# A change to a kernel

A Trainium2 kernel in raw Bass. Each change is traced through the code before it is run; then its result is given, and at the end why.

## The inputs

From the reference program:

~~~python
kernel_name = 'mk_recurrent_d1_jaxref_r4_1ce301'
~~~

The reference program's inputs, by name, type and shape:

~~~text
L0_attn_x: float32 [2, 2048, 256]
L0_attn_W_qkv: float32 [768, 256]
L0_attn_W_proj: float32 [256, 256]
L0_attn_b_proj: float32 [256]
L0_attn_ln_gamma: float32 [256]
L0_attn_ln_beta: float32 [256]
L0_attn_spatial_centers: float32 [256, 2]
L0_ffn_wqkv: float32 [2, 256, 1536]
L0_ffn_q_scale: float32 [2, 64]
L0_ffn_k_scale: float32 [2, 64]
L0_ffn_wo: float32 [2, 512, 256]
L0_ffn_ln_g: float32 [2, 256]
L0_ffn_ln_b: float32 [2, 256]
L0_ffn_w1: float32 [2, 256, 1364]
L0_ffn_b1: float32 [2, 1364]
L0_ffn_w2: float32 [2, 682, 256]
L0_ffn_b2: float32 [2, 256]
~~~

## The kernel

This version passes the check below. Parts that the changes do not touch are left out, as marked.

~~~python
from contextlib import ExitStack
import numpy as np
import concourse.bass as bass
from concourse import mybir
ACT = mybir.ActivationFunctionType
ALU = mybir.AluOpType
AX = mybir.AxisListType
F32 = mybir.dt.float32
F32R = mybir.dt.float32r
BF16 = mybir.dt.bfloat16
I32 = mybir.dt.int32
B, N, D = 2, 2048, 256
NT = N // 128
H, HD = 16, 16
# ... lines 15 to 17 left out
HT = 6
HREM = HID - 5 * 128
DEPTH = 2
# ... lines 21 to 23 left out
class Line:
    def __init__(self, sem):
        self.new_sem, self.ops, self.sem = sem, [], None
    def phase(self, name):
        self.before = self.last() if self.sem is not None else None
        self.sem, self.n = self.new_sem(name), 0
    def do(self, fn, *waits):
        self.n += 1
        self.ops.append((waits, fn, self.sem, 1))
        return (self.sem, self.n)
    def plain(self, fn):
        self.ops.append(((), fn, None, 0))
    def last(self):
        return (self.sem, self.n) if self.n else self.before
    def hold(self, *waits):
        self.ops.append((waits, None, None, 0))
    def branch(self, flag, *waits):
        self.ops.append((waits, flag, "branch", 0))
    def join(self, *waits):
        self.ops.append((waits, None, "join", 0))
    def emit(self, eng):
        seen = {}
        for waits, fn, sem, inc in self.ops:
            for w in waits:
                if w is not None and w[1] > seen.get(w[0], 0):
# ... lines 49 to 62 left out
class Queue(Line):
    def __init__(self):
        self.ops, self.landed = [], {}
    def load(self, sem, out, in_, *waits):
        self.landed[sem] = self.landed.get(sem, 0) + 16
        self.ops.append((waits, lambda e: e.dma_start(out, in_), sem, 16))
        return (sem, self.landed[sem])
def build(nc, i, out):
# ... lines 71 to 79 stand in the diff
    s_xsw = [[[sem(f"xsw{n}{b}{r}") for r in range(2)] for b in range(B)] for n in range(2 * DEPTH)]
    s_xs0 = sem("xs0")
    def phase(name, landed=None, waiting=None):
        before = [l.last() for l in lines] if pe.sem is not None else []
        before += sp.landed.items() if landed is None else landed
        for l in lines:
# ... lines 86 to 89 left out
    dr = lambda name, shape, dt=F32: nc.dram_tensor(name, shape, dt).ap()
    qk3 = dr("qk3", [2, 3, 256, B * N], BF16)
    mrow = dr("mrow", [3, B, H, N], BF16)
    mrow2 = dr("mrow2", [3, B, H, N], BF16)
    s_d = dr("s_d", [B * N, D])
    dmax_d = dr("dmax_d", [128])
    v_d = dr("v_d", [B, 128, NT * H * 17])
    eb_d = dr("eb_d", [128, 3 * 256])
    xs_d = [dr(f"xs{n}", [B, N + 1, 128]) for n in range(2 * DEPTH)]
    R = sb("R", [128, B, NT, D])
# ... lines 100 to 103 left out
    def tokens(ap, b, t, n):
        return ap[b * N + 128 * t:b * N + 128 * (t + n), :].rearrange("(j p) d -> p j d", p=128)
    xs_stored = {}
    def xs_store(n, b, t, count, wait):
        s = s_xsw[n][b][t // count % 2]
        l = sp.load(s, xs_d[n][b, 1 + 128 * t:1 + 128 * (t + count), :].rearrange("(j p) d -> p j d", p=128),
                    R[:, b, t:t + count, 128:256], wait, (s, sp.landed[s]) if s in sp.landed else None)
        for x in range(count):
# ... lines 112 to 116 left out
    def rsqrt_bits(r, v, tmp, *wait):
        d = dve.do(lambda e: e.tensor_scalar(r.bitcast(I32), v.bitcast(I32), 1, None, op0=ALU.logical_shift_right), *wait)
        d = dve.do(lambda e: e.tensor_scalar(r.bitcast(I32), r.bitcast(I32), -1.0, float(0x5F3759DF), op0=ALU.mult, op1=ALU.add), d)
        for _ in range(3):
            d = pool.do(lambda e: e.tensor_tensor(tmp, r, r, op=ALU.mult), d)
            d = pool.do(lambda e: e.tensor_tensor(tmp, tmp, v, op=ALU.mult), d)
            d = pool.do(lambda e: e.tensor_scalar(tmp, tmp, -0.5, 1.5, op0=ALU.mult, op1=ALU.add), d)
            d = pool.do(lambda e: e.tensor_tensor(r, r, tmp, op=ALU.mult), d)
        return d
    def rsqrt_start(r, v, tmp, wait):
        a = act.do(lambda e: e.activation(tmp, v, ACT.Ln, scale=65536.0), wait)
        return act.do(lambda e: e.activation(r, tmp, ACT.Exp, scale=-0.5, bias=eight[0:r.shape[0], :]), a, eight_set)
    def rsqrt_end(r, v, tmp, a):
        d = dve.do(lambda e: e.scalar_tensor_tensor(tmp, r, -0.5, r, op0=ALU.mult, op1=ALU.mult), a)
        d = dve.do(lambda e: e.tensor_tensor(tmp, tmp, v, op=ALU.mult), d)
        return dve.do(lambda e: e.scalar_tensor_tensor(r, tmp, 1.5, r, op0=ALU.add, op1=ALU.mult), d)
    def split(raw, hi, lo, wait, engine=None):
# ... lines 134 to 138 left out
    free = (nc.sbuf_base + 31) // 32 * 32
    class Area:
        def __init__(self, at, end):
            self.at, self.end = at, end
        def new(self, name, shape, dt=F32):
            t = nc.alloc_sbuf_tensor_at(name, shape, dt, offset=self.at)
            self.at += (int(np.prod(shape[1:])) * (2 if dt == BF16 else 4) + 31) // 32 * 32
            assert self.at <= self.end, name
            return t
        def skip(self, size):
            self.at += size
    room = Area(free, nc.sbuf_usable_end)
    QS0 = room.new("QS0", [128, 4, N], BF16)
    KS0 = room.new("KS0", [128, 4, N], BF16)
    at_v1 = room.at
    VB = [None, room.new("V1", [128, NT, H, 17])]
    at_begin = room.at
    VB[0] = room.new("V0", [128, NT, H, 17])
    SBs = [room.new("SBa", [128, 8, D])]
    room.skip(7680)
    at_small = room.at
    MX = room.new("MX", [16, 8])
    KM = room.new("KM", [128, B])
    ccol = room.new("ccol", [128, 3, 2])
    dm, dsc, dgt = (room.new(name, [128, 1]) for name in ("dm", "dsc", "dgt"))
    room.skip(64)
    EB = room.new("EB", [128, 3, 256])
    SBs.append(room.new("SBb", [128, 8, D]))
    at_oc = room.at
    OC = room.new("OC", [128, 2, 4, 512])
    at_second = room.at
# ... lines 170 to 176 stand in the diff
    gamB, betB, bpB = (room.new(name, [128, D]) for name in ("gamB", "betB", "bpB"))
    wp = room.new("wp", [128, 2, D])
    half = room.new("half", [128, 2])
    st2 = [room.new(f"st2{n}", [128, 6]) for n in range(2)]
    mv2 = room.new("mv2", [128, NT, 2])
    ve2, rs2, tm2 = (room.new(f"{name}2", [128, NT]) for name in ("ve", "rs", "tm"))
    at_lims = room.at
    lims = room.new("lims", [128, 2, 32])
    lim2 = room.new("lim2", [128, 2])
    limr = room.new("limr", [1, 2])
    chunks = (1, 2, 3, 0)
    def base_rows(t, n):
        c = chunks.index(t // 4)
        r = 4 * (c % 2) + t % 4
        return SBs[c // 2][:, r:r + n, :]
# ... lines 192 to 203 left out
    pb = Area(at_p, at_rest)
    XH = [pb.new(f"XH{n}", [128, 2, 512], F32R) for n in range(2)]
    XL = [pb.new(f"XL{n}", [128, 2, 512], F32R) for n in range(2)]
    onesb = pb.new("onesb", [128, 4, 128], F32R)
    SQ = [pb.new(f"SQ{n}", [128, 512], F32R) for n in range(2)]
# ... lines 209 to 218 left out
    s_mr = [sem(f"mr{b}") for b in range(B)]
# ... lines 220 to 225 left out
    for t in range(4):
        xl[0, t] = sp.load(sx[7 + t], R[:, 0, t:t + 1, :], tokens(i["x"], 0, t, 1))
    lw = sp.load(s_w, Wraw[:, :, :], i["wqkv_t"].rearrange("(k p) e -> p k e", p=128))
    lid = sp.load(s_c[0], ident[:, :], i["ident"])
    for c in range(1, 8):
        b, t = divmod(4 * c, NT)
        l = sp.load(sx[c - 1], R[:, b, t:t + 4, :], tokens(i["x"], b, t, 4))
# ... lines 233 to 238 left out
    for b in range(B):
# ... lines 240 to 242 left out
    for b in range(B):
        ns_set = pool.do(lambda e, b=b: e.memset(NS[b], 1.0))
    km_set = pool.do(lambda e: e.memset(KM[:, :], 1.0))
    for n in range(2 * DEPTH):
        for b in range(B):
            sp.load(s_xs0, xs_d[n][b, 0:1, :], zero[:, :], z1)
    for b in range(B):
# ... lines 250 to 255 left out
    def next_bank(use):
        uses.append(use)
        n = len(uses) - 1
        return bank(2 + n % 5), freed[uses[n - 5]] if n >= 5 else None
# ... lines 260 to 262 left out
    def ones_of_stack(n):
        done["kones0"] = pool.do(lambda e: e.memset(KS0[96:128, n, :], 1.0), pool.last())
# ... lines 265 to 286 left out
    def x_t(n):
        c, kf = divmod(n, 2)
# ... lines 289 to 294 left out
    def x_hi(n):
        c, kf = divmod(n, 2)
        done["x_hi", n] = act.do(lambda e: e.activation(XH[c % 2][:, kf, :], bank(kf), ACT.Copy),
                                 done["x_t", n], past("qk_mm", 4 * c - 5), past("v_mm", 2 * c - 3))
    def x_lo(n):
        c, kf = divmod(n, 2)
# ... lines 301 to 305 left out
        for n, (w, x, kf) in enumerate(((0, 0, 0), (0, 0, 1), (1, 0, 0), (1, 0, 1), (0, 1, 0), (0, 1, 1))):
# ... lines 307 to 309 left out
    def qk_mm(u):
        c, m = divmod(u, 4)
        X2 = (XH[c % 2], XL[c % 2])
        gb, free = next_bank(("qk", u))
# ... lines 314 to 339 left out
    def norm_mm(u):
        c, m = divmod(u, 4)
        done["norm_mm", u] = pe.do(lambda e: e.matmul(bank(7), onesb[:, m, :], SQ[u % 2][:, :], start=(m == 0), stop=(m == 3)),
                                   done["qk_sq", u], done["ones"], past("norm_max", c - 1))
    def norm_max(c):
        b, n = divmod(c, 4)
        dve.do(lambda e: e.tensor_scalar(NS[b][32 * n:32 * n + 16, :], bank(7)[0:16, :], 1e-9, 4e9, op0=ALU.max, op1=ALU.min),
               done["norm_mm", 4 * c + 3], ns_set)
        done["norm_max", c] = dve.do(lambda e: e.tensor_reduce(MX[:, c:c + 1], bank(7)[32:48, :], AX.X, ALU.max), done["norm_mm", 4 * c + 3])
    def v_mm(n):
        c, j2 = divmod(n, 2)
        X2 = (XH[c % 2], XL[c % 2])
        gb, free = next_bank(("v", n))
        held["v", n] = gb
        for jj in range(2):
            j = 2 * j2 + jj
            w = three(c, gb[:, 256 * jj:256 * jj + 256], 2, lambda w, x, kf: X2[x][:, kf, 128 * j:128 * j + 128],
                      lambda w, x, kf: W2[w][:, kf, 512:768], free)
# ... lines 358 to 365 left out
    def shift_scale(b):
        km = KM[:, b:b + 1]
        for n in range(4):
            d = dve.do(lambda e, n=n: e.tensor_reduce(KM[32 * n:32 * n + 16, b:b + 1], MX[:, 4 * b:4 * b + 4], AX.X, ALU.max),
# ... lines 370 to 372 left out
    def shift_root(b):
        a = act.do(lambda e: e.activation(NS[b], NS[b], ACT.Ln, scale=KM[:, b:b + 1]), done["shift_scale", b])
        done["shift_root", b] = act.do(lambda e: e.activation(NS[b], NS[b], ACT.Exp, scale=0.5), a)
# ... lines 376 to 379 left out
    def bias_stages():
# ... lines 381 to 384 left out
        def squares():
            d = pool.do(lambda e: e.tensor_tensor(flat(dx), flat(dx), flat(dx), op=ALU.mult), done["d"])
            d = pool.do(lambda e: e.tensor_tensor(flat(dy), flat(dy), flat(dy), op=ALU.mult), d)
            done["d"] = pool.do(lambda e: e.tensor_tensor(flat(dx), flat(dx), flat(dy), op=ALU.add), d)
# ... lines 389 to 392 left out
        def greatest():
            d = dve.do(lambda e: e.tensor_reduce(dm[:, :], flat(dx), AX.X, ALU.max), done["d"])
            l = sp.load(s_dm[0], dmax_d.rearrange("(p a) -> p a", a=1), dm[:, :], d)
            done["d"] = sp.load(s_dm[1], dmr, dmax_d.partition_broadcast(128), l)
        def scale():
            d = dve.do(lambda e: e.tensor_reduce(dm[:, :], dmr, AX.X, ALU.max), done["d"])
# ... lines 399 to 402 left out
        def bias():
            a = act.do(lambda e: e.activation(EB[:, :, :], dx, ACT.Exp, scale=dsc[:, :]), done["d"])
            done["bias"] = dve.do(lambda e: e.memset(EB[0:1, 0, :], 1.0), a)
        return [lambda j=j: differences(j) for j in range(3)] + [squares, roots, greatest, scale, bias]
    def stack_pieces(QS, KS, n, gi, shift, *waits):
        b, g = divmod(gi, 4)
        pieces = []
        for dst, part, s, w in ((QS, QPART, s_q[n], 0), (KS, KPART, s_k[n], 1)):
            for x in range(6):
                src = qk3[w, part[x], 64 * g:64 * g + 64, b * N:b * N + N].rearrange("(h d) n -> d h n", d=16)
                pieces.append(lambda dst=dst, x=x, s=s, src=src: sp.load(s, dst[16 * x:16 * x + 16, :, :], src, *waits))
        pieces.append(lambda: sp.load(s_q[n], QS[96:99, :, :], shift[:, b, 4 * g:4 * g + 4, :], *waits))
# ... lines 415 to 418 left out
    def first_stack(n):
        if n == 0:
            done["pieces"] = stack_pieces(QS0, KS0, 0, 0, mrow, *[done["stored", u] for u in range(12, 16)], done["shift_stored", 0], mz, done["kones0"])
# ... lines 422 to 428 left out
    once = [(w_split, -.5 + .01 * n, n) for n in range(2)] + [(w_split, .2, 2), (ones_round, .1, 0), (shift_scale, 4.3, 0), (shift_root, 4.46, 0), (shift, 4.62, 0)]
    once += [(ones_of_stack, 2.5 + .5 * n, n) for n in range(4)] + [(first_stack, 5.3 + .12 * n, n) for n in range(13)]
    second = {x_stats: -.06, x_rsqrt: .15, x_norm: .2}
    todo = [(second.get(stage, c + at[n]) if c == 1 else c + at[n], stage, len(at) * c + n)
            for stage, at in place for c in range(8) for n in range(len(at))]
    todo += [(at, stage, n) for stage, at, n in once]
# ... lines 435 to 441 stand in the diff
        known = {}
        if not first:
            pool.do(lambda e: e.memset(KS[0][96:128, :, :], 1.0))
        kones = pool.do(lambda e: e.memset(KS[1][96:128, :, :], 1.0))
        loads = {}
        s_free = [None] * 2
        def load_stacks(gi):
            n = gi % 2
            loads[gi] = load_stack(QS[n], KS[n], n, gi, shift, *waits(gi), s_free[n])
        if first:
            loads[0] = first
        else:
            load_stacks(0)
        sp.load(s_m, gamB[:, :], i["ln_gamma"].partition_broadcast(128))
        sp.load(s_m, betB[:, :], i["ln_beta"].partition_broadcast(128))
        sp.load(s_m, bpB[:, :], i["b_proj"].partition_broadcast(128))
        sp.load(s_m, half[:, :], i["half"])
# ... lines 459 to 468 stand in the diff
        beside = {}
        def later(k, fn):
            beside.setdefault(k, []).append(fn)
        def xn(b, t):
            return base_rows(t, 1)[:, 0, :] if again else R[:, b, t, :]
        def base_sums(t):
            b, t = divmod(t, NT)
            d = dve.do(lambda e: e.bn_stats(st2[t % 2][:, :], xn(b, t)), *base_waits)
            base_done["sums"] = dve.do(lambda e: e.bn_aggr(mv2[:, t, :], st2[t % 2][:, :]), d)
        def base_var(_):
            base_done["var"] = dve.do(lambda e: e.tensor_scalar(ve2[:, :], mv2[:, :, 1], LN_EPS, None, op0=ALU.add), base_done["sums"])
        def base_rsqrt(_):
            base_done["rsqrt"] = rsqrt_start(rs2[:, :], ve2[:, :], tm2[:, :], base_done["var"])
        def base_rsqrt_end(_):
            base_done["rsqrt"] = rsqrt_end(rs2[:, :], ve2[:, :], tm2[:, :], base_done["rsqrt"])
        def base(t):
            b, t = divmod(t, NT)
            v = base_rows(t, 1)[:, 0, :]
            d = dve.do(lambda e: e.tensor_scalar(v, xn(b, t), mv2[:, t, 0:1], rs2[:, t:t + 1], op0=ALU.subtract, op1=ALU.mult),
                       base_done["rsqrt"], stored.get(4 * (b - 1) + t // 4), *base_waits)
# ... lines 489 to 521 stand in the diff
            j = r % 16
            acc = 6 + k // 16 % 2
# ... lines 524 to 536 stand in the diff
        def divide(k, wait):
            gi, r = divmod(k, 64)
            b, g = divmod(gi, 4)
            c, m = chunks[r // 16], k // 16
            acc = 6 + m % 2
            odd = g % 2
            o = OC[:, g // 2, chunks.index(c), :]
            def sums():
                d = dve.do(lambda e: e.stream_shuffle(SH[:, :], bank(acc), [15 if odd else 16] * 32), wait, known.get("lims"))
                post["sums"] = dve.do(lambda e: e.tensor_scalar(SH[:, :], SH[:, :], 1e-30, None, op0=ALU.max), d)
            def least():
                dve.do(lambda e: e.tensor_reduce(lims[:, 0, m:m + 1], SH[:, :], AX.X, ALU.min), post["sums"])
            def greatest():
                known["lims"] = dve.do(lambda e: e.tensor_reduce(lims[:, 1, m:m + 1], SH[:, :], AX.X, ALU.max), post["sums"])
            def ratio(cols=slice(0, 512)):
                post["ratio"] = dve.do(lambda e: e.reciprocal(RC[:, cols], SH[:, cols]), post["sums"], post.get("end"))
            def scale():
                if not odd:
                    d = dve.do(lambda e: e.scalar_tensor_tensor(o, bank(acc), half[:, 0:1], RC[:, :], op0=ALU.mult, op1=ALU.mult),
                               post["ratio"], lm, oc_free.get(c))
# ... lines 557 to 563 stand in the diff
            at = (2, 3, 5, 6, 7, 8) if m < 30 else (1, 1, 2, 3, 5, 6)
            if m == 31:
                steps = [sums, lambda: ratio(slice(0, 256)), lambda: ratio(slice(256, 512)), *steps[2:]]
                at = (0, 1, 2, 3, 3, 8, 9)
            for x, fn in zip(at, steps):
# ... lines 569 to 592 stand in the diff
            if again:
                later(k0, lambda b=b: base_waits.extend(again(b, [stored.get(4 * (b - 1) + c) for c in range(4)])))
            for t in range(NT):
                later(k0 + t, lambda t=t, b=b: base_sums(NT * b + t))
                later(k0 + 22 + 2 * t, lambda t=t, b=b: base(NT * b + t))
            later(k0 + NT + 1, lambda: base_var(0))
            later(k0 + NT + 2, lambda: base_rsqrt(0))
            later(k0 + NT + 4, lambda: base_rsqrt_end(0))
# ... lines 601 to 610 stand in the diff
                fn()
        return step, known
    def sums_in_range(known, gb, *waits):
        for lim, op in ((0, ALU.min), (1, ALU.max)):
            d = dve.do(lambda e, lim=lim, op=op: e.tensor_reduce(lim2[:, lim:lim + 1], lims[:, lim, :], AX.X, op), known["lims"])
            w = pe.do(lambda e, lim=lim: e.transpose(gb[0:1, 128 * lim:128 * lim + 128], lim2[:, lim:lim + 1], ident[:, :]), d, *waits)
            d = dve.do(lambda e, lim=lim, op=op: e.tensor_reduce(limr[:, lim:lim + 1], gb[0:1, 128 * lim:128 * lim + 128], AX.X, op), w)
# ... lines 618 to 620 left out
    def maxima():
        px = Area(at_p, at_rest)
        mx = [px.new(f"Xmx{n}", [128, 4, NT]) for n in range(2)]
        mx2 = [px.new(f"Xmx2{n}", [128, 4, NT]) for n in range(2)]
# ... lines 625 to 628 left out
        sfree, mxfree, nmfree, done = [None] * 2, [None] * 2, [None] * 2, []
        bfree = [None, None]
        rfree = None
        nb = 0
        for gi in range(8):
            b, g = divmod(gi, 4)
            n = gi % 2
            for dst, part, w in ((QS, QPART, 0), (KS, KPART, 1)):
                for x in range(6):
                    src = qk3[w, part[x], 64 * g:64 * g + 64, b * N:b * N + N].rearrange("(h d) n -> d h n", d=16)
                    l = sp.load(s_q[n], dst[n][16 * x:16 * x + 16, :, :], src, sfree[n])
            for h in range(4):
                for qt in range(NT):
                    f = nb % 2
                    nb += 1
                    for c in range(4):
                        w = pe.do(lambda e, f=f, c=c, h=h, qt=qt, n=n: e.matmul(
                            bank(4 * f + c), QS[n][0:96, h, 128 * qt:128 * qt + 128], KS[n][0:96, h, 512 * c:512 * c + 512],
# ... lines 647 to 659 stand in the diff
            d = dve.do(lambda e, n=n, pb=pb: e.scalar_tensor_tensor(rr[:, :], pb, -1.0, NM[n][:, 0, :], op0=ALU.mult, op1=ALU.subtract), d, rfree)
            bfree[f] = d
            d = dve.do(lambda e, n=n: e.tensor_copy(NM[n][:, 1, :], rr[:, :]), d)
            rfree = dve.do(lambda e, n=n: e.tensor_tensor(NM[n][:, 2, :], rr[:, :], NM[n][:, 1, :], op=ALU.subtract), d)
            nmfree[n] = sp.load(s_mx[n], mrow2[:, b, 4 * g:4 * g + 4, :].rearrange("s h (t p) -> (h t) s p", p=128), NM[n][:, :, :], rfree)
        return nmfree
    WPIECES = 12
    Wl, Wh, Ol, Oh, Wraw2, Oraw = (nc.alloc_sbuf_tensor_at(name, shape, dt, offset=free + 1024 * at) for name, shape, dt, at in (
# ... lines 668 to 676 left out
    def split_piece(raw, hi, lo, wait, first, second):
        a = first.do((lambda e: e.activation(hi, raw, ACT.Copy)) if first is act else (lambda e: e.tensor_copy(hi, raw)), wait)
        return [a, second.do(lambda e: e.tensor_tensor(lo, raw, hi.bitcast(F32), op=ALU.subtract), a)]
    def split_weights(layer, n, first, second=dve):
        if n < 8:
            k, c = n // 4, slice(384 * (n % 4), 384 * (n % 4) + 384)
            weights["split", layer, n] = split_piece(Wraw2[:, k, c], Wh[:, k, c], Wl[:, k, c], weights["w", layer], first, second)
        else:
            weights["split", layer, n] = split_piece(Oraw[:, n - 8, :], Oh[:, n - 8, :], Ol[:, n - 8, :], weights["o", layer], first, second)
    def first_weights(later, freed):
        later(449, lambda: load_weights(0, freed()))
        for n in range(WPIECES):
            later(466 + 3 * n, lambda n=n: split_weights(0, n, dve))
    def last_of_a(later):
        waits = []
        later(1, lambda: shift_scale(1))
        later(3, lambda: shift_root(1))
        later(5, lambda: shift(1))
        stages = bias_stages()
        for n, fn in enumerate(stages):
            later((8, 9, 10, 12, 16, 36, 42, 44)[n], fn)
        later(45, lambda: waits.extend((done["shift_stored", 1], done["bias"])))
        later(66, keep)
        return waits
    def keep():
        s_keep = sem("keep")
        for b in range(B):
            sp.load(s_keep, v_d[b], VB[b][:, :, :, :].rearrange("p t h d -> p (t h d)"), v1, past("v_raw", 15))
        done["kept"] = sp.load(s_keep, eb_d, EB[:, :, :].rearrange("p j n -> p (j n)"), done["bias"])
    banks = [past("x_lo", 14), past("x_lo", 15)] + [None] * 5 + [past("norm_max", 7)]
    for n in range(len(uses) - 5, len(uses)):
        banks[2 + n % 5] = freed[uses[n]]
    phase("M", qk_written, (pool,))
    m_step, m_known = attention("M", mrow, lambda gi: (*qk_written, done["shift_stored", gi // 4], mz), (v1,),
                                first=(done["stack", 12], done["stack", 11]), begin=last_of_a, end=first_weights, banks=banks)
    begin = Area(at_begin, at_small)
    head = Area(begin.at, begin.end)
    R2 = [begin.new(f"R2{n}", [128, 128]) for n in range(3)]
    hh = [begin.new(f"hh{n}", [128, 256], F32R) for n in range(2)]
# ... lines 716 to 722 left out
    head.end = begin.at
# ... lines 724 to 733 left out
    KH = [rest.new(f"KH{b}", [128, 4, 2, 128], F32R) for b in range(B)]
    tail_at = rest.at + 2048
    KL = [rest.new(f"KL{b}", [128, 4, 2, 128], F32R) for b in range(B)]
# ... lines 737 to 747 left out
    VR = [[None] * 3 for b in range(B)]
    for n in range(3):
        for b in range(B):
            VR[b][n] = v_places[n].new(f"VR{b}{n}", [128, 512])
    sg, sxx, sss = ([a.new(f"{name}{n}", [128, 2, D]) for n in range(2)] for name, a in zip(("sg", "sx", "ss_"), outs))
    tab = [area.new(f"tab{n}", [128, 4, 4, LD]) for n, area in enumerate((quarter[2], quarter[1], more))]
# ... lines 754 to 765 left out
    tab.append(more.new("tab3", [128, 4, 4, LD]))
    class Half:
        def __init__(self, n, area):
# ... lines 769 to 771 left out
            self.hh = new("fhh", [128, 2, 512], F32R)
# ... lines 773 to 782 left out
    s_r2 = [[sem(f"r2{layer}{n}") for n in range(3)] for layer in range(DEPTH)]
    s_w1 = [sem(f"w1{layer}") for layer in range(DEPTH)]
    s_w2 = [sem(f"w2{layer}") for layer in range(DEPTH)]
    s_wc = [sem(f"wc{layer}") for layer in range(DEPTH)]
    s_fr = [[sem(f"fr{layer}{b}") for b in range(B)] for layer in range(DEPTH)]
    s_sx, s_ss, s_out = ([sem(f"{name}{n}") for n in range(2)] for name in ("osx", "oss", "out"))
# ... lines 789 to 797 stand in the diff
    m_time = lambda k: MTIME * (k - STEPS - LAG) - GAP
    table_of = ["exp"]
    ready = {}
    R_done = {(b, t): None for b in range(B) for t in range(NT)}
    def need_exp():
        if table_of[0] != "exp":
            exp_and_ln()
            table_of[0] = "exp"
    def everything():
        return [l.last() for l in lines]
# ... lines 808 to 811 left out
    def whole(n, t):
        return table(n, t).unsqueeze(1).to_broadcast([128, LH, 2, 32])
    def rotate(line, out, src, n, t, *waits):
        for a in range(2):
            d = line.do(lambda e, a=a: e.tensor_tensor(
                out[:, :, a, :], src[:, :, 1 - a, :], table(n, t)[:, a:a + 1, :].to_broadcast([128, LH, 32]), op=ALU.mult), *waits)
        return d
    def load_scales(layer, *waits):
        for n, name in enumerate(("q_scale", "k_scale")):
# ... lines 821 to 827 left out
    def scale_table(layer, n):
        for m in range(4):
            src = (qsB if m % 2 == 0 else qsS)[:, m // 2:m // 2 + 1, :, :].to_broadcast([128, 4, 2, 32])
# ... lines 831 to 847 left out
    def attention_layer(layer, T, before, before_q, before_kl, before_scores, before_v, before_p):
# ... lines 849 to 852 left out
        def next_bank(use):
            n = 0 if use[0] == "o" and use[1] >= NI - 3 else (uses[0] - EARLY + 1) % 3
            if layer == 0 and uses[0] < EARLY:
                n = 0
            uses[0] += 1
            if n in users:
                free = freed[users[n]]
# ... lines 860 to 866 stand in the diff
        def load_r2(x):
            b, t = tile(x)
            xs = [xs_stored[2 * layer, b, y] for y in (t - 1, t) if y >= 0]
            r2_load[x] = sp.load(s_r2[layer][x % 3], R2[x % 3][:, :], xs_d[2 * layer][b, 128 * t:128 * t + 128, :],
                                 *xs, past("h_t", x - 3), *before())
        def h_t(x):
            b, t = tile(x)
            gb, free = next_bank(("h", x))
            held["h", x] = gb = gb[:, 0:256]
            pe.do(lambda e: e.transpose(gb[:, 0:128], R[:, b, t, 0:128], ident[:, :]), free, R_done[b, t], *before())
            w = pe.do(lambda e: e.transpose(gb[:, 128:256], R2[x % 3][:, :], ident[:, :]), r2_load[x])
            done["h_t", x] = w
        def h_hi(x):
            gb = held["h", x]
            done["h_hi", x] = act.do(lambda e: e.activation(hh[x % 2][:, :], gb, ACT.Copy), done["h_t", x], past("v_mm", x - 2), *before())
        def h_lo(x):
            gb = held["h", x]
            freed["h", x] = done["h_lo", x] = dve.do(lambda e: e.tensor_tensor(
                hl[x % 2][:, :], gb, hh[x % 2][:, :].bitcast(F32), op=ALU.subtract), done["h_hi", x], past("v_mm", x - 2), *before())
        def project(x, name, part):
            gb, free = next_bank((name, x))
            held[name, x] = gb
            H2, W2 = (hh[x % 2], hl[x % 2]), (Wh, Wl)
            split = [t for n in range(8) for t in weights["split", layer, n]]
            for kf in range(2):
                for y, (l, r) in enumerate(((0, 0), (0, 1), (1, 0))):
                    w = pe.do(lambda e, a=H2[l][:, 128 * kf:128 * kf + 128], c=W2[r][:, kf, 512 * part:512 * part + 512],
                              z=3 * kf + y: e.matmul(gb, a, c, start=(z == 0), stop=(z == 5)),
                              done["h_hi", x], done["h_lo", x], *split, free)
            done[name + "_mm", x] = w
        def q_mm(x):
            project(x, "q", 0)
        def k_mm(x):
            project(x, "k", 1)
        def v_mm(x):
            project(x, "v", 2)
# ... lines 903 to 921 left out
        def q_add(x):
            n = x % 2
            done["q_add", x] = pool.do(lambda e: e.tensor_tensor(
                qa[n][:, :, :, :], qa[n][:, :, :, :], qb[:, :, :, :], op=ALU.add), done["q_rot", x])
# ... lines 926 to 930 left out
        def n_fold(x):
            v = sq[x % 2]
            done["n_fold", x] = pool.do(lambda e: e.tensor_tensor(
                v[:, :, 0:32], v[:, :, 0:32], v[:, :, 32:64], op=ALU.add), done["q_sq", x], done["k_sq", x])
        def n_sum(x):
            n = x % 2
            d = dve.do(lambda e: e.tensor_reduce(ss[n][:, :], sq[n][:, :, 0:32], AX.X, ALU.add), done["n_fold", x])
# ... lines 938 to 946 left out
        def k_scale(x):
            n = x % 2
            k2 = kr[n][:, :, :, :].rearrange("p h a d -> p h (a d)")
            done["k_scale", x] = pool.do(lambda e: e.tensor_tensor(
                k2, k2, sr[n][:, 8:16].unsqueeze(2).to_broadcast([128, LH, LD]), op=ALU.mult), done["n_end", x], done["k_raw", x])
# ... lines 952 to 957 left out
        def k_add(x):
            n = x % 2
            done["k_add", x] = pool.do(lambda e: e.tensor_tensor(
                ka[n][:, :, :, :], ka[n][:, :, :, :], kb[:, :, :, :], op=ALU.add), done["k_rot", x])
        def heads_t(x, name, src, ready):
            gb, free = next_bank((name, x))
# ... lines 964 to 978 left out
            freed["qt", x] = done["q_lo", x] = dve.do(lambda e: e.tensor_tensor(
                QL[x % 2][:, :, :], gb, QH[x % 2][:, :, :].bitcast(F32), op=ALU.subtract), done["q_hi", x])
# ... lines 981 to 991 left out
        def scores(z):
            x, p = divmod(z, 4)
            b, t = tile(x)
            cols, parts = keys(t)
            k = len(parts)
            for y, (Q, K) in enumerate(((QH, KH), (QH, KL), (QL, KH))):
                for h in range(2):
                    w = pe.do(lambda e, h=h, y=y, a=Q[x % 2][64 * h:64 * h + 64, p, :],
                              c=K[b][64 * h:64 * h + 64, p, 0:k, :].rearrange("p t k -> p (t k)"): e.matmul(
                        lbank(3 + h)[:, cols], a, c, start=(y == 0), stop=(y == 2)),
                        done["q_hi", x], done["q_lo", x], done["k_hi", x], done["k_lo", x], past("mask_min", z - 1), *before_scores())
            done["scores", z] = w
# ... lines 1004 to 1036 left out
        def p_copy(z):
            k = len(keys(tile(z // 4)[1])[1])
            pb = held["p", z]
# ... lines 1040 to 1060 left out
        def o_mm(x):
            gb, free = next_bank(("o", x))
# ... lines 1063 to 1104 left out
    def ffn_layer(layer, T, attn, before, before_late):
        last = layer == DEPTH - 1
# ... lines 1107 to 1144 left out
        def x_t(n):
            q, kf = divmod(n, 2)
# ... lines 1147 to 1151 left out
        def x_affine(n):
            q, kf = divmod(n, 2)
# ... lines 1154 to 1156 left out
        def x_hi(n):
            q, kf = divmod(n, 2)
# ... lines 1159 to 1161 left out
        def x_lo(n):
            q, kf = divmod(n, 2)
# ... lines 1164 to 1168 left out
        def hidden(v, name, mt):
# ... lines 1170 to 1172 left out
            free = freed[users[n]] if n in users else attn["mask_min", 4 * NI - 1]
# ... lines 1174 to 1229 left out
        def set_u5(half):
            ready["u5", layer, half] = dve.do(lambda e: e.tensor_copy(
                halves[half].u5[:, :], ucol[:, :].to_broadcast([128, 512])), ready["wc", layer], *waits(half * NG // 2))
        def second(v):
            q, m = divmod(v, HT)
            split = [t for n in range(HT) for t in ready["W2", layer, n]]
            free = None if m else past("add", q - 1) if q else attn["p_copy", 4 * NI - 1]
# ... lines 1237 to 1241 left out
            for y in range(4):
                acc = lbank(5 + y // 2)[:, 256 * (y % 2):256 * (y % 2) + 256]
                cols = slice(128 * y, 128 * y + 128)
                for z, (l, r) in enumerate(pairs):
                    w = pe.do(lambda e, a=l[:, cols], c=r[:, m, :], acc=acc, y=y, z=z, k=len(pairs): e.matmul(
                        acc, a, c, start=(m == 0 and z == 0 and y % 2 == 0), stop=(m == HT - 1 and z == k - 1), skip_group_check=True),
                        done["u_hi", v], done["u_lo", v], *split, free, attn["p_copy", 4 * NI - 2])
            done["second", v] = w
        def add(q):
            for b in range(B):
                v = R[:, b, 2 * q:2 * q + 2, :]
                d = dve.do(lambda e, b=b, v=v: e.tensor_tensor(
                    v, v, lbank(5 + b).rearrange("p (j d) -> p j d", j=2), op=ALU.add), done["second", HT * q + HT - 1])
                R_done[b, 2 * q] = R_done[b, 2 * q + 1] = done["add", q, b] = d
                if not last:
                    xs_store(2 * layer + 2, b, 2 * q, 2, d)
            done["add", q] = d
        def load_out(q):
            for b in range(B):
                waits = (past("plus_x", 2 * (q - 1) + b), *before_late())
                done["sx", q, b] = sp.load(s_sx[b], sxx[b][:, :, :], tokens(i["x"], b, 2 * q, 2), *waits)
                done["ss", q, b] = sp.load(s_ss[b], sss[b][:, :, :], tokens(s_d, b, 2 * q, 2), *waits, *(m_known["stored", 1, c] for c in range(4)))
        def tanh(n):
            q, b = divmod(n, 2)
            table_of[0] = "gelu"
            done["tanh", n] = act.do(lambda e: e.activation(sg[b][:, :, :], R[:, b, 2 * q:2 * q + 2, :], ACT.Tanh, scale=0.5),
                                     done["add", q, b], past("out", n - 2), *before_late())
        def silu(n):
            q, b = divmod(n, 2)
            v = sg[b][:, :, :]
            done["silu", n] = dve.do(lambda e: e.scalar_tensor_tensor(
                v, v, 1.0, R[:, b, 2 * q:2 * q + 2, :], op0=ALU.add, op1=ALU.mult), done["tanh", n])
# ... lines 1274 to 1277 left out
        def plus_x(n):
            q, b = divmod(n, 2)
            v = sg[b][:, :, :]
            d = done["plus_x", n] = dve.do(lambda e: e.scalar_tensor_tensor(
                v, v, 0.5, sxx[b][:, :, :], op0=ALU.mult, op1=ALU.add), done["times_s", n], done["sx", q, b])
            done["out", n] = sp.load(s_out[b], out[b, 256 * q:256 * q + 256, :].rearrange("(j p) d -> p j d", p=128), v, d)
        place = ((load_r2, (-21,)), (x_stats, (-15.67,)), (x_rsqrt, (-13.17,)), (x_norm, (-11.22,)), (x_norm2, (-11.21,)), (x_t, (-7.41, -5.67)), (x_affine, (-6.77, -3.07)),
# ... lines 1285 to 1287 left out
                 (second, (9.98, 11.29, 17.38, 19.99, 21.3, 25.21)), (add, (26.73,)))
        if last:
            place = ((load_r2, (-32.5,)), (x_stats, (-29.42,)), (x_rsqrt, (-14.51,)), (x_norm, (-11.81,)), (x_norm2, (-11.8,)), (x_t, (-7.41, -5.66)), (x_affine, (-6.77, -5.02)),
# ... lines 1291 to 1293 left out
                     (second, (9.98, 11.29, 15.64, 19.99, 21.3, 25.21)), (add, (26.73,)), (load_out, (18,)), (tanh, (28.23, 28.75)),
                     (silu, (29.55, 30.21)), (times_s, (31.47, 32.13)), (plus_x, (32.79, 33.5)))
        first = {load_r2: -21, x_stats: -15.67, x_rsqrt: -12.99}
        todo = [(T + FTIME * q + (first.get(stage, at[n]) if q == 0 else at[n]), lambda stage=stage, x=len(at) * q + n: stage(x))
                for stage, at in place for q in range(NG) for n in range(len(at))]
        if last:
            todo.append((T + FTIME * (NG - 1) + 5, lambda: ready.update(flag=sums_in_range(
                m_known, lbank(7), done["x_affine", 2 * NG - 1]))))
# ... lines 1302 to 1305 left out
    T = 0.0
    for layer in range(DEPTH):
        TF = T + 32.4 * LTIME
        after = lambda name, layer=layer: (lambda *_: gates[name, layer])
        none = lambda *_: ()
        if layer == 0:
# ... lines 1312 to 1318 stand in the diff
            gates[name, layer] = everything()
        todo += attn + ffn_layer(layer, TF, stages, after("heads"), after("attn"))
        todo += [(t, lambda name=name, gate=gate: gate(name)) for name, t in (
            ("weights", T + LTIME * (NI - 1 - 1.1)), ("heads", T + LTIME * (NI - 1 - .42)), ("attn", T + LTIME * (NI - 1 + 2.34)),
            ("early", TF + FTIME * (NG / 2 + 1.2)), ("late_x", TF + FTIME * (NG - 1) - 1.1), ("end", TF + FTIME * NG + 5))]
        t = T + LTIME * 5
        todo.append((t, lambda layer=layer: load_ffn_weights(layer, *(gates["end", 0] if layer else gates["all", "m"]))))
        todo += [(t + LTIME * (1.5 + n), lambda n=n, layer=layer: split_ffn_weights(layer, n)) for n in range(14)]
        if layer + 1 < DEPTH:
            todo.append((TF, lambda layer=layer: [l.phase(f"L{layer + 1}") for l in lines]))
            t = TF + 20
            todo.append((t, lambda layer=layer: load_weights(layer + 1, *gates["attn", layer])))
            todo.append((t, lambda layer=layer: load_scales(layer + 1, *gates["attn", layer])))
            todo += [(t, lambda n=n, layer=layer: load_table(layer + 1, n, *gates["attn", layer])) for n in range(4)]
            todo += [(t + 12 + 6 * n, lambda n=n, layer=layer: split_weights(layer + 1, n, act, pool)) for n in range(WPIECES)]
            todo.append((TF + FTIME + 16, lambda layer=layer: swap_scales(layer + 1)))
# ... lines 1335 to 1338 left out
    m_stored = [lambda c=c: m_known["stored", B - 1, c] for c in chunks]
    todo += [(m_time(k), lambda k=k: m_step(k)) for k in range(FIRST, STEPS + LAG + 20)]
    todo += [(m_time(494) + .01, lambda: m_gate("begin", *m_stored[:2], lambda: done["kept"])),
             (m_time(STEPS) + .01, lambda: m_gate("scores")), (m_time(STEPS + LAG - 1) + .001, lambda: m_gate("values")),
             (m_time(STEPS + LAG + 6) + .01, lambda: m_gate("all", *m_stored)),
             (m_time(STEPS + LAG) + .02, lambda: [l.phase("L0") for l in lines])]
# ... lines 1345 to 1355 left out
    written = tuple(sp.landed.items())
    for l in (*lines, sp):
        l.branch(flag, ready["flag"])
    phase("X")
# ... lines 1360 to 1362 left out
    for b in range(B):
        sp.load(s_kept, VB[b][:, :, :, :].rearrange("p t h d -> p (t h d)"), v_d[b])
    kept2 = sp.load(s_kept, EB[:, :, :].rearrange("p j n -> p (j n)"), eb_d)
    def xn_again(b, waits):
        for c in range(4):
            l = sp.load(s_ag[c], base_rows(4 * c, 4), tokens(i["x"], b, 4 * c, 4), waits[c])
            for t in range(4 * c, 4 * c + 4):
                d = dve.do(lambda e, t=t: e.bn_stats(st2[t % 2][:, :], base_rows(t, 1)[:, 0, :]), l)
                d = dve.do(lambda e, t=t: e.bn_aggr(mv2[:, t, :], st2[t % 2][:, :]), d)
        d = dve.do(lambda e: e.tensor_scalar(ve2[:, :], mv2[:, :, 1], LN_EPS, None, op0=ALU.add), d)
        d = rsqrt(rs2[:, :], ve2[:, :], tm2[:, :], d)
        for t in range(NT):
            d = dve.do(lambda e, t=t: e.tensor_scalar(base_rows(t, 1)[:, 0, :], base_rows(t, 1)[:, 0, :], mv2[:, t, 0:1], rs2[:, t:t + 1],
# ... lines 1376 to 1378 left out
    step, y_known = attention("Y", mrow2, lambda gi: shifts, (kept2,), again=xn_again)
    for k in range(STEPS + LAG + 20):
# ... lines 1381 to 1384 left out
    for q in range(NG):
        for b in range(B):
            l = [sp.load(s_y[n], P[n][:, 0:512].rearrange("p (j d) -> p j d", j=2), tokens(src, b, 2 * q, 2), d)
                 for n, src in enumerate((i["x"], s_d))]
            x, so, g = (P[n][:, 0:512] for n in range(3))
            y = R[:, b, 2 * q:2 * q + 2, :].rearrange("p j d -> p (j d)")
            a = act.do(lambda e, g=g, y=y: e.activation(g, y, ACT.Tanh, scale=0.5), d)
            d = dve.do(lambda e, g=g, y=y: e.scalar_tensor_tensor(g, g, 1.0, y, op0=ALU.add, op1=ALU.mult), a)
            d = dve.do(lambda e, g=g, so=so: e.tensor_tensor(g, g, so, op=ALU.mult), d, l[1])
            d = dve.do(lambda e, g=g, x=x: e.scalar_tensor_tensor(g, g, 0.5, x, op0=ALU.mult, op1=ALU.add), d, l[0])
            d = sp.load(s_y[2], out[b, 256 * q:256 * q + 256, :].rearrange("(j p) d -> p j d", p=128), P[2][:, 0:512].rearrange("p (j d) -> p j d", j=2), d)
# ... lines 1396 to 1426 left out
    before, own = np.where(j >= a, 0.0, -1e30), np.where(j <= a, 0.0, -1e30)
    mask = np.concatenate([before, own, before], axis=1).astype(f)
    return {"ident": np.eye(128, dtype=f), "ones": ones, "half": half, "rot": np.ascontiguousarray(rot), "mask": mask}
def arrays_of(inputs):
# ... lines 1431 to 1434 left out
    order = [[(4 * (2 * k + (r % 32) // 16) + r // 32) * HD + r % 16 for r in range(128)] for k in range(2)]
# ... lines 1436 to 1469 left out
~~~

## The check

Each version is built for the chip and then run in the instruction-level simulator with its race detector on. The run must end, and the outputs must be finite and agree with the reference within bounds. A version can fail by a data race, a semaphore race, a deadlock, NaN or inf, wrong values, a read of memory that it has not written, or a refusal by the build. The simulator fills memory that was never written with NaN and refuses most reads of bytes that still belong to an earlier tile.

## Change 1, to the kernel above

~~~diff
--- before.py
+++ after.py
@@ -71,9 +71,9 @@
     ctx = ExitStack()
     sb = lambda name, shape, dt=F32, c=ctx: c.enter_context(nc.sbuf_tensor(name, shape, dt))
     sem = lambda name: ctx.enter_context(nc.semaphore(name))
-    ps = [ctx.enter_context(nc.psum_tensor(f"ps{n}", [128, 1024], F32)) for n in range(4)]
-    def bank(n):
-        return ps[n // 2][:, 512 * (n % 2):512 * (n % 2) + 512]
+    ps = ctx.enter_context(nc.psum_tensor("ps", [128, 4096], F32))
+    def bank(n, count=1):
+        return ps[:, 512 * n:512 * (n + count)]
     pe, act, dve, pool = (Line(lambda ph, n=n: sem(f"{n}_{ph}")) for n in ("pe", "act", "dve", "pool"))
     sp = Queue()
     lines = (pe, act, dve, pool)
@@ -170,7 +170,7 @@
     QS = (QS0, room.new("QS1", [128, 4, N], BF16))
     KS = (KS0, room.new("KS1", [128, 4, N], BF16))
     at_p = room.at
-    P = [room.new(f"P{n}", [128, 1024]) for n in range(6)]
+    P = [room.new(f"P{n}", [128, 1536]) for n in range(4)]
     at_rest = room.at
     SH = room.new("SH", [128, 512])
     RC = room.new("RC", [128, 512])
@@ -435,7 +435,8 @@
     for at, stage, n in sorted(todo, key=lambda s: s[0]):
         stage(n)
     qk_written = [done["stored", u] for u in range(28, 32)]
-    STEPS, LAG, NP = 512, 2, 6
+    STEPS, LAG, NP = 512, 2, 4
+    GROUPS = -(-4 * STEPS // 3)
     def attention(tag, shift, waits, kept, first=None, again=None, begin=None, end=None, banks=None):
         s_m = sem(tag + "m")
         s_so = [sem(f"{tag}so{n}") for n in range(4)]
@@ -459,10 +460,8 @@
         lm = sp.load(s_m, wp[:, :, :], i["wproj"].rearrange("k p d -> p k d"))
         load_stacks(1)
         pb = pool.do(lambda e: e.tensor_tensor(betB[:, :], betB[:, :], bpB[:, :], op=ALU.add), lm, kones)
-        sfree = known["slots"] = [(banks[2 * n], banks[2 * n + 1]) if banks else () for n in range(3)]
-        pfree = [None] * NP
-        accfree = known["accumulators"] = [banks[6], banks[7]] if banks else [None, None]
-        slots, unit = [0, 1, 2], [0]
+        bfree = known["banks"] = [(t,) for t in banks] if banks else [()] * 8
+        pfree = [()] * NP
         base_done = {}
         stored = {}
         oc_free = {}
@@ -489,33 +488,34 @@
             p = pool.do(lambda e: e.tensor_tensor(v, v, gamB[:, :], op=ALU.mult), d, lm)
             base_done[b, t] = pool.do(lambda e: e.tensor_tensor(v, v, betB[:, :], op=ALU.add), p, pb)
         exp_done = {}
-        def scores(k):
-            gi, r = divmod(k, 64)
-            c, j = chunks[r // 16], r % 16
-            n = gi % 2
-            for p in range(2):
-                s = slots.pop(0)
-                slots.append(s)
-                for h in range(2):
-                    hh = 2 * p + h
-                    w = pe.do(lambda e, s=s, h=h, hh=hh: e.matmul(
-                        ps[s][:, 512 * h:512 * h + 512], KS[n][0:99, hh, 128 * j:128 * j + 128],
-                        QS[n][0:99, hh, 512 * c:512 * c + 512], start=True, stop=True),
-                        *loads[gi], kones if n or not first else None, *sfree[s])
-                u = unit[0] % NP
-                unit[0] += 1
-                a = act.do(lambda e, s=s, u=u: e.activation(P[u][:, :], ps[s][:, :], ACT.Exp), w, pfree[u])
-                sfree[s] = (a,)
+        def scores(m):
+            s, p = 3 * (m % 2), m % NP
+            units = range(3 * m, min(3 * m + 3, 4 * STEPS))
+            for x, u in enumerate(units):
+                k, hh = divmod(u, 4)
+                gi, r = divmod(k, 64)
+                c, j, n = chunks[r // 16], r % 16, gi % 2
+                w = pe.do(lambda e, x=x, hh=hh, j=j, c=c, n=n: e.matmul(
+                    bank(s + x), KS[n][0:99, hh, 128 * j:128 * j + 128], QS[n][0:99, hh, 512 * c:512 * c + 512], start=True, stop=True),
+                    *loads[gi], kones if n or not first else None, *bfree[s + x])
+                if r == 63 and hh == 3:
+                    s_free[n] = w
+                    if gi + 2 < 8:
+                        load_stacks(gi + 2)
+            size = len(units)
+            a = act.do(lambda e: e.activation(P[p][:, 0:512 * size], bank(s, size), ACT.Exp), w, *pfree[p])
+            for x, u in enumerate(units):
+                bfree[s + x] = (a,)
+                k = u // 4
+                c, j = chunks[k % 64 // 16], k % 16
+                t = a
                 if c == 0 and j < 3:
                     np_ = 128 if j < 2 else 1
-                    v = P[u][0:np_, :].rearrange("p (h q) -> p h q", h=2)[:, :, 1:257]
-                    a = dve.do(lambda e, v=v, np_=np_: e.tensor_tensor(
-                        v, v, EB[0:np_, j:j + 1, :].to_broadcast([np_, 2, 256]), op=ALU.mult), a, *kept)
-                exp_done[k, p] = (a, u)
-            if r == 63:
-                s_free[n] = w
-                if gi + 2 < 8:
-                    load_stacks(gi + 2)
+                    v = P[p][0:np_, 512 * x + 1:512 * x + 257]
+                    t = dve.do(lambda e, v=v, np_=np_, j=j: e.tensor_tensor(v, v, EB[0:np_, j, :], op=ALU.mult), a, *kept)
+                exp_done[u] = (t, P[p][:, 512 * x:512 * x + 512])
+            if m == GROUPS - 1:
+                known["scores"] = w
         def values(k):
             gi, r = divmod(k, 64)
             b, g = divmod(gi, 4)
@@ -524,13 +524,14 @@
             odd = g % 2
             vf = VB[b][:, j, :, :].rearrange("p h d -> p (h d)")
             for hh in range(4):
-                a, u = exp_done[k, hh // 2]
+                u = 4 * k + hh
+                a, p = exp_done[u]
                 v0 = 17 * (4 * g + hh) - (16 if odd else 0)
                 lhs = vf[:, v0:v0 + 32]
-                w = pe.do(lambda e, hh=hh, lhs=lhs, u=u: e.matmul(
-                    bank(acc)[32 * hh:32 * hh + 32, :], lhs, P[u][:, 512 * (hh % 2):512 * (hh % 2) + 512],
-                    start=(j == 0), stop=(j == 15), skip_group_check=True), a, *kept, accfree[acc - 6])
-                pfree[u] = w
+                w = pe.do(lambda e, hh=hh, lhs=lhs, p=p: e.matmul(
+                    bank(acc)[32 * hh:32 * hh + 32, :], lhs, p,
+                    start=(j == 0), stop=(j == 15), skip_group_check=True), a, *kept, *bfree[acc])
+                pfree[u // 3 % NP] = (w,)
             if j == 15:
                 divide(k, w)
         post = {}
@@ -557,7 +558,7 @@
                 else:
                     d = dve.do(lambda e: e.scalar_tensor_tensor(RC[:, :], bank(acc), half[:, 1:2], RC[:, :], op0=ALU.mult, op1=ALU.mult),
                                post["ratio"])
-                accfree[acc - 6] = post["end"] = d
+                bfree[acc], post["end"] = (d,), d
             def both():
                 post["end"] = dve.do(lambda e: e.tensor_tensor(o, o, RC[:, :], op=ALU.add), post["end"])
             steps = [sums, ratio, scale, both, least, greatest] if odd else [sums, ratio, scale, least, greatest]
@@ -569,24 +570,21 @@
                 later(k + LAG + x, fn)
             if g == 3:
                 for tt in range(4):
-                    later(k + LAG + (9 + tt if m < 31 else 3 + tt // 2), lambda tt=tt: project(b, c, tt))
-        projected = {}
-        def project(b, c, tt):
-            if tt == 0:
-                projected["slot"] = slots.pop(0 if (b, c) != (B - 1, chunks[-1]) else -1)
-            s = projected["slot"]
+                    x, on = {30: (14 + tt // 2, 2), 31: (3 + tt // 2, tt // 2)}.get(m, (9 + tt, acc))
+                    later(k + LAG + x, lambda tt=tt, on=on: project(b, c, tt, on))
+        def project(b, c, t, on):
             for kf in range(2):
                 w = pe.do(lambda e, kf=kf: e.matmul(
-                    ps[s][:, 256 * tt:256 * tt + 256], OC[:, kf, chunks.index(c), 128 * tt:128 * tt + 128], wp[:, kf, :],
-                    start=(kf == 0), stop=(kf == 1)), post["end"], lm, *sfree[s])
-            if tt == 3:
-                v = base_rows(4 * c, 4)
-                d = dve.do(lambda e: e.tensor_tensor(v, ps[s][:, :].rearrange("p (t d) -> p t d", t=4), v, op=ALU.add),
-                           w, *[base_done[b, 4 * c + x] for x in range(4)])
-                sfree[s] = (d,)
+                    bank(on)[:, 256 * (t % 2):256 * (t % 2) + 256], OC[:, kf, chunks.index(c), 128 * t:128 * t + 128], wp[:, kf, :],
+                    start=(kf == 0), stop=(kf == 1)), post["end"], lm, *bfree[on])
+            if t % 2:
+                v = base_rows(4 * c + t - 1, 2)
+                d = dve.do(lambda e: e.tensor_tensor(v, bank(on).rearrange("p (t d) -> p t d", t=2), v, op=ALU.add),
+                           w, *[base_done[b, 4 * c + x] for x in (t - 1, t)])
+                bfree[on] = (d,)
+            if t == 3:
                 oc_free[c] = w
-                slots.append(s)
-                known["stored", b, c] = stored[4 * b + c] = sp.load(s_so[c], tokens(s_d, b, 4 * c, 4), v, d)
+                known["stored", b, c] = stored[4 * b + c] = sp.load(s_so[c], tokens(s_d, b, 4 * c, 4), base_rows(4 * c, 4), d)
         base_waits = begin(later) if begin else []
         for b in range(B):
             k0 = 36 + 256 * b + 20 * b
@@ -601,10 +599,9 @@
         if end:
             end(later, lambda: s_free[0])
         def step(k):
-            if k < STEPS:
-                scores(k)
-                if k == STEPS - 1:
-                    known["scores"], known["order"] = pe.last(), tuple(slots)
+            for m in ((4 * k // 3,), (4 * k // 3,), (4 * k // 3, 4 * k // 3 + 1))[k % 3]:
+                if m < GROUPS:
+                    scores(m)
             if LAG <= k < STEPS + LAG:
                 values(k - LAG)
             for fn in beside.pop(k, ()):
@@ -647,13 +644,13 @@
                             start=True, stop=True), l, bfree[f])
                     for c in range(2):
                         d = dve.do(lambda e, f=f, c=c, h=h, qt=qt, n=n: e.tensor_reduce(
-                            (mx if c == 0 else mx2)[n][:, h, qt:qt + 1], ps[2 * f + c][:, :], AX.X, ALU.max), w, mxfree[n])
+                            (mx if c == 0 else mx2)[n][:, h, qt:qt + 1], bank(4 * f + 2 * c, 2), AX.X, ALU.max), w, mxfree[n])
                     bfree[f] = d
             sfree[n] = w
             d = dve.do(lambda e, n=n: e.tensor_tensor(mx[n][:, :, :], mx[n][:, :, :], mx2[n][:, :, :], op=ALU.max), d)
             f = nb % 2
             nb += 1
-            pb = ps[2 * f][0:64, 0:128]
+            pb = bank(4 * f)[0:64, 0:128]
             w = pe.do(lambda e, n=n, pb=pb: e.transpose(pb, mx[n][:, :, :].rearrange("p h t -> p (h t)"), ident[:, :]), d, bfree[f])
             mxfree[n] = w
             d = dve.do(lambda e, n=n, pb=pb: e.tensor_scalar(NM[n][:, 0, :], pb, -1.0, None, op0=ALU.mult), w, nmfree[n])
@@ -789,9 +786,8 @@
     NI = B * NT
     NG = NT // 2
     def lbank(n):
-        if n in (0, 7):
-            return bank(6 if n == 0 else 7)
-        return bank(2 * m_known["order"][(n - 1) // 2] + (n - 1) % 2)
+        return bank(LBANKS[n])
+    LBANKS = (6, 3, 2, 4, 5, 0, 1, 7)
     LTIME, FTIME = 13.05, 22.61
     MTIME, GAP, EARLY = 1.84, 1.0, 6
     FIRST = 490
@@ -860,7 +856,7 @@
             elif layer > 0:
                 free = None
             else:
-                free = m_known["accumulators"][0] if n == 0 else m_known["slots"][m_known["order"][0]][0]
+                free, = m_known["banks"][LBANKS[n]]
             users[n] = use
             return lbank(n), free
         r2_load = {}
@@ -1312,7 +1308,7 @@
             attn, stages = attention_layer(
                 layer, T, after("begin", "m"), after("scores", "m"), after("scores", "m"), after("values", "m"),
                 lambda x: gates["begin" if x < 2 else "values" if x < 4 else "all", "m"],
-                lambda: (*m_known["slots"][m_known["order"][2]], m_known["accumulators"][1]))
+                lambda: [t for n in (5, 6, 7) for t in m_known["banks"][LBANKS[n]]])
         else:
             attn, stages = attention_layer(layer, T, after("early", 0), none, after("late_x", 0), after("end", 0), none, none)
         def gate(name, layer=layer):
~~~

### Trace

1. Hunks in order.
 - `ps` becomes one [128, 4096] PSUM tensor; `bank(n, count)` slices it.
 - `P`: six [128, 1024] tiles become four [128, 1536].
 - `NP` = 4, `GROUPS` = ceil(2048/3) = 683.
 - State: `bfree` holds one tuple per bank and replaces `sfree`/`accfree`; `pfree` holds tuples.
 - `scores(m)`: three 512-column units, banks 0-2 or 3-5, one Exp, EB product per unit, stack loads inside the loop.
 - `values`: one `exp_done` entry per unit.
 - `divide` end: `bfree[acc]`.
 - `project`: runs in the accumulator bank, in bank 2 for m=30, in banks 0 and 1 for m=31.
 - `step`: four groups per three steps.
 - `maxima`: slices of the new tensor.
 - `lbank`: fixed map (6, 3, 2, 4, 5, 0, 1, 7), with `next_bank` and `before_p` reading `bfree`.

2. Space and legality. P was 6·1024·4 = 24576 bytes per partition and is now 4·1536·4 = 24576, so `at_rest` stays. The PSUM tensor is 16 KiB per partition, all eight banks. Each matmul writes 512 columns or fewer inside one bank. The Exp reads up to 1536 fp32; the Trainium skill (Advanced Engine Details) says one instruction may read several PSUM banks, and ScalarE's PSUM limit is 4K elements. The tail uses `P[n]` for n < 3 and columns 0:512, inside the new tiles. Legal.

3. Does every unit get issued before its reader? Step 0 gives m=0, step 1 gives 1, step 2 gives 2 and 3, step 3 gives 4. Step 511 (511%3=1) gives 681; step 512 gives 682 and 683, and 683 fails `m < GROUPS`. Group 682 holds units 2046 and 2047. `values(k-2)` needs units through 4k-5. At step 2 that is unit 3, group 1; at step 513 it is unit 2047, group 682, issued at 512. Closed.

4. P reuse. Group m overwrites the slot of group m-4, units 3m-12..3m-10. For k%3=0, m=4k/3 and the last unit is 4k-10, read by `values(k-3)`, issued at step k-1. For k%3=1 the last is 4k-11; for k%3=2 the two groups end at 4k-12 and 4k-9. All belong to `values(k-3)`. Example: step 5 issues group 7 over group 3 (units 9-11), read by `values(2)` at step 4. So `pfree[u // 3 % NP] = (w,)` is current with nothing to spare. PE matmuls finish in program order by the skill's TensorE page, so the last reader's count covers earlier ones.

5. Score banks. Group m waits per bank on `*bfree[s + x]`, the Exp of m-2, or at the start the `banks` entries: five refilled from `freed`, two from x_lo, one from norm_max. That is eight entries, each wrapped as `(t,)`. Exp waits on the last matmul, after its siblings. Partial group 682 reads `bank(0, 2)`, both just written. Closed.

6. EB product. Unit x is changed in columns 512x+1..512x+256, matching `EB[0:np_, j, :]` in shape. `values` waits on `t`, the DVE token after the Exp. A neighbouring unit that is not changed keeps the Exp token and different columns. Closed.

7. Stack loads. Unit 255 (k=63, hh=3) is first in group 85, issued at step 64. Its `w` becomes `s_free[0]`, then unit 256 uses stack 1, whose load exists. Does `later(449, ...)` see gi=6's release? Unit 1791 is in group 597, issued at step 448 (4·448//3 = 597). Yes, one step early. Lambdas bind j, c, n by default arguments.

8. Ordinary projection, m=28: k=463, acc=6. Scale is at x=5, `both` at 6, projections at 9..12, steps 474..477. t=1 adds on DVE and sets `bfree[6]`; t=2 waits on it. `values` for m=30 first writes bank 6 at step 482 and waits on the second add. The second start clears only written-bits while the other half's group is already complete. m=29 stores at step 493, before the gate "begin" at 494 reads chunks 1 and 2. Closed.

9. m=30: k=495, projections at x=14 and 15, steps 511 and 512, bank 2. Last scores use of bank 2 is group 680 at step 510, before. Group 681 uses banks 3-5; group 682 uses banks 0-1 only. `post["end"]` still belongs to m=30, since m=31 divides at 513. Bank 6 is freed by scale at step 499 and not borrowed again, as the early layer uses need. Closed inside attention.

10. m=31: sums at 513, ratios at 514 and 515, scale and `both` at 516. These are registered before the projections of 516, so `post["end"]` is ready. t=0,1 use bank 0 and t=2,3 use bank 1 at 517. Both wait for Exp 682. The store at 517 precedes gate "all" at 520.

11. Deadlock. Every wait names an operation issued earlier: scores wait on earlier Exps, Exp on older `values`, projection on earlier DVE work. Loads wait on a PE matmul already issued. No cycle is visible.

12. Hand-over to layer 0. `scores` there writes banks 4 and 5 after gate "values", taken after step 513, which covers Exp 681. `before_p` returns the releases of banks 0, 1 and 7; previously it returned a slot pair released at 517 and accumulator 7. `known["scores"]` is set at step 512, before gate "scores" at `m_time(STEPS) + .01`.

13. `next_bank` in layer 0: uses 0-5 take bank 6. Use 6 takes n=1, bank 3, final after step 511. The former `order` also existed only after 511, so use 6 cannot be earlier. Use 7 takes n=2, bank 2, final only after step 512. Could use 7 fall between m_time(511) = -6.52 and m_time(512) = -4.68? Then it would take the first add's token, and projections t=2,3 would overwrite its bank. The attention layer's place table is left out, so this stays undecided; no printed line shows such a use.

14. `maxima`: f=0,1 and c=0,1 give `bank(0,2)`, `bank(2,2)`, `bank(4,2)`, `bank(6,2)`, the old pairs. The transpose target `bank(4 * f)` is the former `ps[2 * f]` start. Closed.

15. Weighing. The rings, bank releases and drain steps close with exact counts. The riskiest access is layer 0's first use of bank 2 beside the late m=30 projection, guarded by `free, = m_known["banks"][LBANKS[n]]` when called after step 512. If its hidden time is earlier, a PSUM race comes first. No printed line shows a failure, so the forecast is a pass.

Verdict before the run: it passes the check (chance of passing: 74 in 100).

### Result

The version passed the check.

## Why change 1 passed

A near version failed with a data race:

~~~text
PsumBankConflict: PSUM bank conflict (core 0): Activation READ(ps) and the earlier PE WRITE(ps) both use PSUM bank 6, partitions 0-31, and nothing orders them: the earlier instruction is PE instruction #4592 and engine Activation is only synchronized with PE instructions through #4586.
Prior Instruction I-5764 :  PE Matmult out=[dt.float32@ps_set+3072:[[4096, 128], [1, 256]]] in=[dt.float32@wp_74_set+256:[[512, 128], [1, 256]], dt.float32@OC_62_set+3072:[[4096, 128], [1, 128]]] start_tensor_calc=False stop_tensor_calc=True tile_size=(128, 128) tile_position=(0, 0)  update:S[pe_M]++1
[cut]
~~~

From that version to this one:

~~~diff
--- before.py
+++ after.py
@@ -571,5 +571,6 @@
             if g == 3:
                 for tt in range(4):
-                    later(k + LAG + (9 + tt if m < 31 else 3 + tt // 2), lambda tt=tt: project(b, c, tt, acc if m < 31 else tt // 2))
+                    x, on = {30: (14 + tt // 2, 2), 31: (3 + tt // 2, tt // 2)}.get(m, (9 + tt, acc))
+                    later(k + LAG + x, lambda tt=tt, on=on: project(b, c, tt, on))
         def project(b, c, t, on):
             for kf in range(2):
@@ -787,5 +788,5 @@
     def lbank(n):
         return bank(LBANKS[n])
-    LBANKS = (6, 2, 3, 4, 5, 0, 1, 7)
+    LBANKS = (6, 3, 2, 4, 5, 0, 1, 7)
     LTIME, FTIME = 13.05, 22.61
     MTIME, GAP, EARLY = 1.84, 1.0, 6
~~~

Attention and layer 0 share PSUM while their steps interleave. Layer 0's first six uses take index 0, and `LBANKS` maps that to bank 6. `next_bank` looks in `bfree` only when `n in users` is false. After that layer 0 tracks its own frees, and `project` never sees them because it waits on `*bfree[on]`.

In the near version the m=30 projection ran in `acc`, bank 6, at steps 506 to 509, after the "begin" gate at 494. The printed matmul identifies it:
- `ps_set+3072` is column 0 of bank 6.
- `OC_62_set+3072` is kf=1, chunk index 2, tt=0.
- `wp_74_set+256` is kf=1.

The message has an Activation read of bank 6 that is synchronized only through PE #4586, while the projection is #4592. The reader is likely `q_sq`.

The line `{30: (14 + tt // 2, 2), 31: (3 + tt // 2, tt // 2)}` moves that projection to bank 2 at steps 511 and 512, after its last scores group, 680, at step 510. Bank 6 then belongs to layer 0 once the scale at step 499 has freed it. The swapped `LBANKS` gives layer 0's first use outside bank 6 bank 3, whose last group, 681, is issued at 511, and leaves bank 2 for the next use.

The rule that unordered engines may not share a bank and quadrant comes from the message and the Trainium skill's PSUM page.

On a chip. No chip run of this version is shown, and a pass in the simulator leaves that open.

The trace in hindsight. The forecast was right. Step 9 decided it: bank 6 is "freed by scale at step 499 and not borrowed again, as the early layer uses need". That is what the near version broke, though the step gives it one sentence. 

Step 15 ranked bank 2 as the riskiest access, while the shown failure is in bank 6. Step 13 rested on the left-out place table. The pass shows no conflict in this run from layer 0's first use of bank 2, use 7. Its exact time against step 512 remains unprinted.

To carry over. When a drain step borrows a PSUM bank while the next phase already runs, check that the next phase has not taken over that bank with its own record of frees. Check too that it reads the borrowed bank's release only after the last borrower is issued.
